# A change to a kernel

A Trainium2 kernel in raw Bass. Each change is traced through the code before it is run; then its result is given, and at the end why.

## The inputs

The reference program's inputs, by name, type and shape:

~~~text
L0_attn_x: float32 [8, 512, 128]
L0_attn_ln1_w: float32 [128]
L0_attn_Wq: float32 [128, 128]
L0_attn_Wk: float32 [128, 128]
L0_attn_Wv: float32 [128, 128]
L0_attn_rel_bias: float32 [32, 16]
L0_attn_scale: float32 [16]
L0_attn_Wo: float32 [128, 128]
L0_attn_ln2_w: float32 [128]
L0_attn_W1: float32 [128, 512]
L0_attn_W2: float32 [512, 128]
L0_ffn_router_w: float32 [8, 128]
L0_ffn_gate_w: float32 [8, 352, 128]
L0_ffn_up_w: float32 [8, 352, 128]
L0_ffn_down_w: float32 [8, 128, 352]
~~~

## The kernel

This version passes the check below. Parts that the changes do not touch are left out, as marked.

~~~python
from contextlib import ExitStack
import numpy as np
import concourse.bass as bass
from concourse import mybir
ALU = mybir.AluOpType
ACT = mybir.ActivationFunctionType
AX = mybir.AxisListType.X
F32 = mybir.dt.float32
BF16 = mybir.dt.bfloat16
I32 = mybir.dt.int32
P = 128
# ... lines 12 to 18 stand in the diff
NU = UNITS * GROUPS
LN_EPS = 1e-5
# ... lines 21 to 23 left out
PE_AT = (dict(val=1, turn0=4, turn1=8, xt=-5, qk0=-4, qk1=-2, rx=3, logits=4, vsum=1, o0=3, o1=3, yt=5, wo=6, zt=7, h0=8, h1=9, h2=10, h3=10, ffn_a=12, ffn=13, count=6, peel00=5, peel01=6, peel10=9, peel11=10),
    dict(rx=0, logits=1, vsum=0, count=3, o0=1, o1=2, yt=3, wo=5, zt=6, h0=7, h1=7, h2=7, h3=7, ffn_a=8, ffn=8))
ACT_AT = (dict(val=2, seed=1, xt=-6, qk0=-5, qk1=-2, out0=12, out1=1, rx=2, rexp=6, yt=4, ysq=12, zt=7, h0=8, h1=9, h2=10, h3=10, xb2=3, part0=4, half0=4, last0=6, part1=8, half1=9, last1=10, xar=-7, xa=1),
    dict(out1=0, rx=0, xb2=2, rexp=3, yt=4, zt=6, ysq=6, h0=6, h1=6, h2=7, h3=7, xa=3))
DVE_AT = (dict(norm0=-3, norm1=1, norm2=1, lg=2, top2=3, top2b=3, vsum=0, o0=1, o1=1, wo=4, ffn=13, astat=13, place=5, place2=6, tab0=6, tab1=6, tab2=9, ln=16, xstat=16, xb=19),
    dict(lg=1, top2=1, top2b=2, vsum=0, place=3, place2=3, tab0=4, tab1=17, tab2=21, o0=1, o1=2, wo=5, ffn=8, astat=9, ln=12, xstat=13, xb=15))
POOL_AT = (dict(far=9, yroot=11, aroot=14, xroot=19, sc0=5, sc1=10, sc2=13, sc3=17, sc4=22, sc5=22, sc6=23, sc7=23),
    dict(yroot=6, aroot=9, xroot=9, sc0=0, sc1=5, sc2=8, sc3=10, sc4=11, sc5=11, sc6=11, sc7=11))
# ... lines 32 to 38 stand in the diff
ROUTE_USES = ("rx", "logits", "count")
def bucket_starts(buckets, max_distance):
# ... lines 41 to 44 left out
    of = np.where(d < exact, d, np.minimum(big, buckets - 1))
    return [int(d[np.argmax(of >= r)]) for r in range(exact, buckets)]
def block_kernel(nc, x_d, ln1_d, wq_d, wk_d, wv_d, rel_d, scale_d, wo_d, ln2_d, w1_d, w2_d,
                 router_d, gate_d, up_d, down_d, out_d):
    NB, S, D = x_d.shape
    BUCKETS, H = rel_d.shape
    DH = D // H
    HID = w1_d.shape[1]
    E, I, _ = gate_d.shape
# ... lines 54 to 56 left out
    HC = HID // P
# ... lines 58 to 62 left out
    WEXP = 2 * I + len(IC) * P
    starts = bucket_starts(BUCKETS, 128)
    assert (S, D, DH, T, H) == (512, P, 8, 4, 16)
    UNUSED = STILES - 2 * NTOK // P
    LAST_ROW = DUMMY + (UNUSED - 1) * P
    assert UNUSED <= E
    slots_d = nc.dram_tensor("slots", [E * REGION + E * P, ROW], F32)
# ... lines 70 to 78 stand in the diff
        def sem(name):
            return ctx.enter_context(nc.semaphore(name))
# ... lines 81 to 83 left out
        arena = sb("arena", [P, WALL0 + E * WEXP])
        KS = arena[:, 0:4096].bitcast(BF16).rearrange("p (h t) -> p h t", h=H)
        QS = arena[:, 4096:8192].bitcast(BF16).rearrange("p (h t) -> p h t", h=H)
        TAB = arena[:, 8192:14336].rearrange("p (h c) -> p h c", h=H)
        V2 = [arena[:, at:at + 2048].rearrange("p (t c) -> p t c", t=T) for at in (WALL0, 14336)]
        V2F = [arena[:, at:at + 1024].rearrange("p (t c) -> p t c", t=2) for at in (WALL0 + 2048, 16384)]
        EB = [arena[:, 17408 + 1024 * u:17408 + 1024 * (u + 1)] for u in range(UNITS)]
        PP = arena[:, WALL0 + 3072:WALL0 + 4608].bitcast(BF16).rearrange("p (m c s) -> p m c s", m=2, c=3)
        QK = arena[:, WALL0 + 4608:WALL0 + 5632].rearrange("p (t c) -> p t c", t=T)
        SQ = arena[:, WALL0 + 5632:WALL0 + 6656].rearrange("p (t c) -> p t c", t=T)
        XAR = arena[:, WALL0 + 6656:WALL0 + 7168].rearrange("p (t c) -> p t c", t=T)
        XART = arena[:, WALL0 + 7168:WALL0 + 7680]
        WALL = arena[:, WALL0:WALL0 + E * WEXP]
        assert E * WEXP >= 7680
        WQKV = sb("WQKV", [P, 3 * D])
        WO = sb("WO", [P, D])
        W1 = sb("W1", [P, HID])
        W2 = sb("W2", [P, HC, D])
        RT = sb("RT", [P, E])
        LNW = sb("LNW", [P, 2])
        SCB = sb("SCB", [P, H])
        IDN = sb("IDN", [P, P])
        NIB = sb("NIB", [P, P], BF16)
        TRI = sb("TRI", [P, P])
        ONES = sb("ONES", [P, P])
# ... lines 109 to 115 left out
        XSUM = sb("XSUM", [P, NB])
# ... lines 117 to 120 left out
        YN = sb("YN", [P, T, D])
        YT = sb("YT", [P, S])
        Y = sb("Y", [P, T, D])
        VROW = sb("VROW", [1, D])
        ZT = sb("ZT", [P, S])
        H1T = sb("H1T", [P, HC, S])
# ... lines 127 to 137 left out
        XB = [XBA[:, r] for r in range(2)]
        XBT = sb("XBT", [P, S])
        R = 2 * T
# ... lines 141 to 156 left out
        NTE = sb("NTE", [P, E], I32)
        NTF = sb("NTF", [P, 4, E])
# ... lines 159 to 168 stand in the diff
        SCM = sb("SCM", [P, 2, max(FIRST, EARLY - FIRST, STILES - EARLY), E])
        XGA = sb("XGA", [P, INNER * ROW])
        YSA = sb("YSA", [P, INNER * D])
        XGB = arena[:, 8192:8192 + (RING - INNER) * ROW]
        YSB = arena[:, 8192 + (RING - INNER) * ROW:8192 + (RING - INNER) * (ROW + D)]
# ... lines 174 to 176 left out
        WST = [a[:, 512 * k:512 * (k + 1)] for a, n in ((YSA, 2), (XGA, 2), (WSX, 3)) for k in range(n)]
        NST = len(WST)
# ... lines 179 to 181 left out
        WSEL = [arena[:, 2 * I * r:2 * I * (r + 1)] for r in range(4)]
        MOE0 = 4 * 2 * I
        XGT = [arena[:, MOE0 + P * r:MOE0 + P * (r + 1)] for r in range(2)]
        SGB = [arena[:, MOE0 + 2 * P + NIC * P * r:MOE0 + 2 * P + NIC * P * (r + 1)] for r in range(2)]
# ... lines 186 to 192 stand in the diff
        x_in = [sem(f"x_in{i}") for i in range(4)]
        w_in = sem("w_in")
        rel_in = sem("rel_in")
        w2_in = sem("w2_in")
        const_rdy = sem("const_rdy")
        wq_rdy = sem("wq_rdy")
# ... lines 199 to 206 stand in the diff
        var_rdy = sem("var_rdy")
        rseed_rdy = sem("rseed_rdy")
# ... lines 209 to 266 left out
        assert EARLY * P <= 2 * (NTOK - 2 * S) - E * (P - 1)
        assert FIRST * P <= 2 * (NTOK - 4 * S) - E * (P - 1)
        block = ctx.enter_context(nc.Block())
        x_v = x_d.rearrange("b (i p) d -> p (b i) d", p=P)
        out_v = out_d.rearrange("b (i p) d -> p (b i) d", p=P)
        N_W, N_REL, N_W2 = 5, 3, 4
# ... lines 273 to 278 stand in the diff
                          key=PE_AT[body >= NB].get)
        def use1(body, k):
            return sum(len(uses(c)) for c in range(body)) + uses(body).index(k)
        def bank1(body, k):
            return M1S[use1(body, k) % 2]
# ... lines 284 to 289 left out
        def due(v, b, n):
            c, r = divmod(NU * b + n - v, NU)
# ... lines 292 to 294 left out
        FY = [arena[:, 1024 * r:1024 * (r + 1)].rearrange("p (k t d) -> p k t d", k=2, t=T) for r in range(NB)]
        SUMS = [SC[:, 0, 0:512], SC[:, 0, 512:1024], SC[:, 1, 0:512], SC[:, 1, 512:1024], M0[:, :], OA[:, :], M1S[0][:, :], M1S[1][:, :]]
# ... lines 297 to 335 left out
        def mul_first(eng, g, u):
            e = EB[u].rearrange("p (j c) -> p j c", j=2)
            h0 = col(g, 2 * u)
            tab = TAB[:, h0:h0 + 3:2, :].rearrange("p j (a c) -> p j a c", a=3)[:, :, 0:3:2, :]
            v = e[:, :, 0:256].rearrange("p j (a c) -> p j a c", a=2)
            return eng.tensor_tensor(v, v, tab, ALU.mult)
        def mul_mid(eng, g, u):
            e = EB[2 + u].rearrange("p (j c) -> p j c", j=2)
            h0 = col(g, 2 * u)
# ... lines 345 to 347 left out
        def store(sp, b):
            if b in OUT_POOL:
                sp.wait_ge(f_out[1], OUT_POOL.index(b) + 1)
            else:
                sp.wait_ge(f_out[0], OUT_VECTOR.index(b) + 1)
# ... lines 353 to 358 left out
        def lots_at(b, n):
            u = NU * b + n
            first, second = NU * (NB - 2) + WEIGHTS_AT[0], NU * (NB - 1) + WEIGHTS_AT[1]
# ... lines 362 to 370 left out
        def _(sp):
# ... lines 372 to 374 left out
            with nc.allow_non_contiguous_dma(reason="small vectors"):
# ... lines 376 to 379 left out
                sp.dma_start(RB[:, :], rel_d.rearrange("r h -> h r")).then_inc(rel_in, 16)
                sp.dma_start(SCP[:, :], scale_d.rearrange("(h a) -> h a", a=1)).then_inc(rel_in, 16)
                sp.dma_start(NWB[:, 0:H], bass.AP(scale_d.tensor, scale_d.offset, [[0, P], [1, H]])).then_inc(rel_in, 16)
# ... lines 383 to 386 left out
                sp.dma_start(RT[:, :], router_d.rearrange("e h -> h e")).then_inc(w2_in, 16)
# ... lines 388 to 404 stand in the diff
                    sp.wait_ge(wt_full, i - NST + 1)
# ... lines 406 to 412 left out
            def stack(b):
# ... lines 414 to 421 left out
                def rows(h0, n, done):
                    at = 2 * r * 3 * P * S + h0 * S
                    sp.wait_ge(parts_out[0], 16 * (b + 1))
                    for c in range(3):
                        sp.dma_start(QS[24 * c:24 * c + 24, h0:h0 + n, :],
                                     bass.AP(parts_d, at + c * P * S, [[H * S, DH], [0, 3], [1, n * S]])
                                     ).then_inc(done, 16)
                    sp.wait_ge(parts_out[1], 16 * (b + 1))
                    for c in range(3):
                        sp.dma_start(KS[24 * c:24 * c + 24, h0:h0 + n, :],
                                     bass.AP(parts_d, at + 3 * P * S, [[H * S, DH], [P * S, 3], [1, n * S]])
                                     ).then_inc(done, 16)
                for half in range(2):
                    if b == NB - 1 and half:
                        for i in range(NHI, NHI + 4):
                            stage(i)
                    if b > 0:
                        sp.wait_ge(qk_done, NU * (b - 1) + NU // 2 * (half + 1))
# ... lines 440 to 446 stand in the diff
            sp.wait_ge(dummy_rdy, 2)
# ... lines 448 to 453 left out
            def load(s, r, it):
# ... lines 455 to 461 left out
                sp.dma_start(XG[r][:, :], slots_d.ap()[bass.ds(row, P), :]).then_inc(xg_in[r], 16)
# ... lines 463 to 466 left out
            for s in range(EARLY):
# ... lines 468 to 474 left out
                if PADS_AT <= s < PADS_AT + E:
                    row = sp.value_load(PADI[0:1, s - PADS_AT:s - PADS_AT + 1], min_val=0, max_val=DUMMY)
                    e = s - PADS_AT
                    sp.dma_start(slots_d.ap()[bass.ds(row, P), :], pads_d.ap()[P * e:P * (e + 1), :]).then_inc(pad_out, 16)
# ... lines 479 to 494 left out
        def _(pe):
# ... lines 496 to 501 left out
            def turn4(bank, src):
# ... lines 503 to 511 stand in the diff
                turn4(M0, XAR).then_inc(m0_full, 1)
            def pre_qk(b, i):
                take0(b, 1 + i)
                if b == 0 and i == 0:
                    pe.wait_ge(wq_rdy, 1)
                for k in range(2):
                    t = 2 * i + k
                    mm = pe.matmul(M0[:, 2 * D * k:2 * D * (k + 1)], XART[:, P * t:P * (t + 1)], WQKV[:, 0:2 * D], start=True, stop=True)
                mm.then_inc(m0_full, 1)
            def pre_val(b):
                take0(b, 3)
                for t in range(T):
                    mm = pe.matmul(M0[:, D * t:D * (t + 1)], XART[:, P * t:P * (t + 1)], WQKV[:, 2 * D:3 * D], start=True, stop=True)
                mm.then_inc(m0_full, 1)
            def pre_turn(b, m):
                take0(b, 4 + m)
                pe.wait_ge(qk_norm, b + 1)
                for t in range(T):
# ... lines 530 to 542 stand in the diff
                    pe.wait_ge(nib_rdy, 1)
# ... lines 544 to 551 stand in the diff
                    pe.wait_ge(kq_first, 16 * 6)
                elif u == 0 and (g % 2 == 0 or b == 0 and g == 1):
                    pe.wait_ge(kq_in[g // 2], 16 * 6 * (b + 1))
                s = SC[:, n % 2, :]
                if u < 2:
                    for i in range(2):
                        h = HG * g + 2 * u + i
                        mm = pe.matmul(s[:, 512 * i:512 * i + 512], KS[0:ROWS, h, 0:P], QS[0:ROWS, h, :], start=True, stop=True)
                elif u < 4:
                    for i in range(2):
                        h = HG * g + 2 * (u - 2) + i
                        pe.matmul(s[:, 512 * i:512 * i + 384], KS[0:ROWS, h, P:2 * P], QS[0:ROWS, h, P:4 * P], start=True, stop=True)
                        mm = pe.matmul(s[:, 512 * i + 384:512 * i + 512], KS[0:ROWS, h, 3 * P:4 * P], QS[0:ROWS, h, 3 * P:4 * P],
                                       start=True, stop=True)
                else:
                    for i in range(4):
                        h = HG * g + i
                        mm = pe.matmul(s[:, 256 * i:256 * i + 256], KS[0:ROWS, h, 2 * P:3 * P], QS[0:ROWS, h, 2 * P:4 * P],
                                       start=True, stop=True)
                mm.then_inc(qk_done, 1)
            def pv(b, g, vals, t, q0, n, probs, first=False, last=False):
                for j in range(4):
                    h = col(g, j)
                    mm = pe.matmul(OA[32 * j:32 * j + 32, q0:q0 + n], vals[:, t, 32 * h:32 * h + 32], probs(j),
# ... lines 576 to 604 left out
            def ffn(body, tiles):
# ... lines 606 to 608 left out
                for t in tiles:
                    for c in range(HC):
                        mm = pe.matmul(M1[:, P * t:P * (t + 1)], H1T[:, c, P * t:P * (t + 1)], W2[:, c, :],
                                       start=c == 0, stop=c == HC - 1)
                return mm
            def on_m1(body, k):
# ... lines 615 to 617 left out
                if k in ("o0", "o1"):
                    pe.wait_ge(o_out, 2 * b + 2)
                    for i in range(2):
                        t = 2 * int(k[1]) + i
                        for bank in range(2):
                            mm = pe.transpose(M1[:, 256 * i + P * bank:256 * i + P * (bank + 1)],
                                              OS[:, bank, P * t:P * (t + 1)], IDN[:, :])
                elif k == "vsum":
                    mm = pe.matmul(M1[0:1, 0:P], XSUM[:, b:b + 1], WQKV[:, 2 * D:3 * D], start=True, stop=True)
                elif k == "yt":
                    pe.wait_ge(yn_rdy, b + 1)
                    mm = turn4(M1, YN)
                elif k == "wo":
# ... lines 631 to 633 left out
                    for t in range(T):
                        mm = pe.matmul(M1[:, P * t:P * (t + 1)], YT[:, P * t:P * (t + 1)], WO[:, :], start=True, stop=True)
                elif k == "zt":
                    pe.wait_ge(*drained(body, "wo"))
                    mm = turn4(M1, Y)
                elif k in ("h0", "h1", "h2", "h3"):
# ... lines 640 to 643 left out
                    mm = pe.matmul(M1[:, :], W1[:, P * c:P * (c + 1)], ZT[:, :], start=True, stop=True)
                elif k == "ffn":
                    mm = ffn(body, range(T // 2, T))
                elif k == "rx":
                    pe.wait_ge(xb_rdy, b + 1)
                    for t in range(T):
                        mm = pe.transpose(M1[:, P * t:P * (t + 1)], XB[b % 2][:, t, 0, 0:D], IDN[:, :])
                elif k == "logits":
                    pe.wait_ge(*drained(body, "rx"))
                    for t in range(T):
                        mm = pe.matmul(M1[:, E * t:E * (t + 1)], XBT[:, P * t:P * (t + 1)], RT[:, :], start=True, stop=True)
                else:
                    pe.wait_ge(route_m, b // 2 + 1)
                    pe.matmul(M1[:, 0:R * E], TRI[:, :], MM[:, :, :].rearrange("p t e -> p (t e)"), start=True, stop=False,
                              skip_group_check=True)
                    for t in range(R):
                        mm = pe.matmul(M1[:, E * (t + 1):E * (R + 1)], ONES[:, :],
                                       MM[:, t, :].unsqueeze(1).broadcast_to([P, R - t, E]), start=False, stop=t == R - 1,
                                       skip_group_check=True)
                mm.then_inc(full1(body, k)[0], 1)
            def weights(i):
# ... lines 665 to 669 left out
                for j, (kind, a, c) in enumerate(lots[i]):
                    i0, k = IC[c] if kind == "d" else (P * j, P)
                    mm = pe.transpose(M0[0:k, P * j:P * (j + 1)], WST[i % NST][:, i0:i0 + k], IDN[:, :])
                mm.then_inc(wt_full, 1)
            def xt(s, r, nload):
                pe.wait_ge(xg_in[r % RING], nload)
                pe.wait_ge(xt_rdy, s)
                pe.transpose(M0[:, 0:P], XG[r % RING][:, 0:D], IDN[:, :]).then_inc(xt_full, 1)
            def gu(s, r):
# ... lines 679 to 681 left out
                for m in range(2):
                    for c, (i0, n) in enumerate(IC):
                        mm = pe.matmul(SC[0:n, r % 2, 512 * m + P * c:512 * m + P * (c + 1)], WSEL[s % 4][:, I * m + i0:I * m + i0 + n],
                                       XGT[r % 2], start=True, stop=True)
                    mm.then_inc((gate_full, up_full)[m], 1)
            def down(s, r, off):
# ... lines 688 to 690 left out
                for c, (i0, n) in enumerate(IC):
                    mm = pe.matmul(OA[:, 0:P], HTB[r % 2][0:n, P * c:P * (c + 1)],
                                   WALL[0:n, bass.ds(off + 2 * I + P * c, P)], start=c == 0, stop=c == NIC - 1)
                mm.then_inc(y_full, 1)
# ... lines 695 to 703 left out
            def early(s):
                if s == 0:
                    pe.wait_ge(table_rdy, 1)
                    pe.wait_ge(exp_done, NU * NB)
                    pe.wait_ge(wt_free, NWT)
                    pe.wait_ge(xg_in[0], 16)
                    pe.transpose(M0[:, 0:P], XG[0][:, 0:D], IDN[:, :]).then_inc(xt_full, 1)
                if s == 1:
                    pe.wait_ge(o_out, 2 * NB)
                if s == FIRST:
                    pe.wait_ge(table_rdy, 2)
                step(s, s % RING, s // RING)
            pe.wait_ge(const_rdy, 1)
            keep_busy(9)
            pre_xt(0)
            keep_busy(2)
            for i in range(2):
# ... lines 721 to 738 stand in the diff
                at = PE_AT[b >= NB]
                for n in positions(b):
# ... lines 741 to 746 stand in the diff
                            pv23(*before)
                        if u == 2 and b < NB or n == 0 and b == NB:
# ... lines 749 to 753 left out
                    for m in range(2):
                        if 1 <= due(PRE[f"turn{m}"], b, n) < NB:
                            pre_turn(due(PRE[f"turn{m}"], b, n), m)
                        for k in range(2):
                            if 1 <= due(PRE[f"peel{m}{k}"], b, n) < NB:
                                peel(due(PRE[f"peel{m}{k}"], b, n), m, k)
                    if 2 <= due(PRE["xt"], b, n) < NB:
                        pre_xt(due(PRE["xt"], b, n))
                    for i in range(2):
                        if 2 <= due(PRE[f"qk{i}"], b, n) < NB:
                            pre_qk(due(PRE[f"qk{i}"], b, n), i)
# ... lines 765 to 777 left out
            for b in BY_TENSOR:
                pe.wait_ge(yt_in[b], 16)
                for k in range(2):
                    mm = pe.matmul(SUMS[b], IDN[:, :], FY[b][:, k, :, :].rearrange("p t d -> p (t d)"), start=k == 0, stop=k == 1)
                mm.then_inc(sum_full, 1)
        @block.scalar
        def _(act):
            def exp_unit(b, n):
                u = n % UNITS
                act.wait_ge(qk_done, NU * b + n + 1)
# ... lines 788 to 790 left out
                act.activation(EB[u], SC[:, n % 2, :], ACT.Exp).then_inc(exp_done, 1)
            def pre_copy(b, k):
                act.wait_ge(m0_full, USES0 * b + k + 1)
                if k == 0:
                    act.activation(XART[:, :], M0[:, :], ACT.Copy, accum_out=XSUM[:, b:b + 1]).then_inc(m0_free, 1)
                    return
                if k < 3:
                    if k == 1 and b >= 1:
                        act.wait_ge(ss_rdy, b)
                    ts = slice(2 * (k - 1), 2 * k)
                    act.activation(QK[:, ts, :], M0[:, :], ACT.Copy)
                    act.activation(SQ[:, ts, :], M0[:, :], ACT.Square).then_inc(m0_free, 1)
                    return
                if b == 0:
                    act.wait_ge(v2_const, 2)
                if b >= 2:
                    act.wait_ge(pv_done, 12 * (b - 1))
                v2 = V2[b % 2].rearrange("p t (n s) -> p t n s", s=64)
                v = M0[:, :].rearrange("p (t n a d) -> p t n a d", t=T, a=2, d=DH)
                act.activation(v2[:, :, :, 0:8], v[:, :, :, 0, :], ACT.Copy)
                act.activation(v2[:, :, :, 48:56], v[:, :, :, 1, :], ACT.Copy).then_inc(m0_free, 1)
            def root_seeds(b):
# ... lines 813 to 817 left out
                act.activation(RSQ[:, :], RSQ[:, :], ACT.Exp, scale=-0.5).then_inc(seed_rdy, 1)
            def x_seeds(k):
# ... lines 820 to 824 left out
                act.activation(RSR[:, :, n0:n1], RSR[:, :, n0:n1], ACT.Exp, scale=-0.5).then_inc(rseed_rdy, 1)
# ... lines 826 to 850 left out
            def out_bank(b, bank):
                act.wait_ge(pv_done, 12 * b + 6 * (bank + 1))
                if b > 0:
                    act.wait_ge(*full1(b, "o1"))
                act.activation(OS[:, bank, :], OA[:, :], ACT.Copy).then_inc(o_out, 1)
            def evac(body, k):
                act.wait_ge(*full1(body, k))
                dst, func = {"yt": (YT[:, :], ACT.Copy), "zt": (ZT[:, :], ACT.Copy),
                             "rx": (XBT[:, :], ACT.Copy)}.get(k) or (H1T[:, int(k[1]), :], ACT.Relu)
# ... lines 860 to 863 left out
            def silu(s, r):
                act.wait_ge(gate_full, s + 1)
                for k, c0, c1 in CHUNKS:
                    ins = act.activation(SGB[r % 2][0:k, c0:c1], SC[0:k, r % 2, c0:c1], ACT.Silu)
                ins.then_inc(sg_rdy, 1)
            def evac_y(s, r):
                act.wait_ge(y_full, s + 1)
                act.activation(YS[r % RING], OA[:, 0:P], ACT.Copy, scale=XG[r % RING][:, D:D + 1]).then_inc(ys_rdy, 1)
            def step(s, r):
                if s + 1 < STILES:
                    evac_x(s + 1, r + 1)
                if s < STILES:
# ... lines 876 to 885 stand in the diff
            xar(0)
# ... lines 887 to 904 stand in the diff
                for n in positions(b):
                    for i in lots_at(*divmod(NU * b + n - 1, NU)):
                        act.wait_ge(wt_full, i + 1)
                        if i == NHI:
                            act.wait_ge(pv_done, 3 * GROUPS * (NB - 1))
# ... lines 910 to 919 stand in the diff
                        pre_copy(due(PRE["val"], b, n), 3)
                    for m in range(2):
                        if 1 <= due(PRE[f"part{m}"], b, n) < NB:
                            first_part(due(PRE[f"part{m}"], b, n), m)
                        if 1 <= due(PRE[f"half{m}"], b, n) < NB:
                            second_part(due(PRE[f"half{m}"], b, n), m)
# ... lines 926 to 929 left out
                    for k, name in enumerate(("xt", "qk0", "qk1")):
                        if 2 <= due(PRE[name], b, n) < NB:
                            pre_copy(due(PRE[name], b, n), k)
# ... lines 933 to 954 left out
                    if b % 2 and b >= 3 and n == at["rexp"]:
                        act.wait_ge(route_d, (b - 1) // 2)
                        act.activation(EX[:, :, :], EX[:, :, :], ACT.Exp).then_inc(route_e, 1)
# ... lines 958 to 964 left out
            def final_seeds(q):
# ... lines 966 to 969 left out
                act.activation(y, y, ACT.Exp, scale=-0.5).then_inc(f_seed, 1)
# ... lines 971 to 989 left out
        def _(dve):
            steps = [0]
            def link(ins):
                steps[0] += 1
                ins.then_inc(dve_step, 1)
                dve.wait_ge(dve_step, steps[0])
# ... lines 996 to 1030 left out
            link(dve.tensor_scalar(RB[:, :], RB[:, :], SCP[:, 0:1], None, ALU.mult))
            dve.memset(CMW, 0.0)
            dve.memset(BR[:, 0:P + 1], NEG)
            exact = BUCKETS // 2
            dve.tensor_copy(BR[:, P + 1:P + exact], RB[:, 1:exact])
            ends = starts[1:] + [2 * P]
            for r in range(exact, BUCKETS):
                a, z = starts[r - exact], ends[r - exact]
                last = dve.tensor_copy(BR[:, P + a:P + z], RB[:, r:r + 1].broadcast_to([H, z - a]))
            link(last)
# ... lines 1041 to 1048 stand in the diff
                                       SQ[:, :, :].rearrange("p t c -> p (t c)").rearrange("p (g d h) -> p g h d", d=DH, h=H), AX, ALU.add))
                dve.tensor_scalar(SS[:, :], SS[:, :], KQ_EPS, None, ALU.add).then_inc(ss_rdy, 1)
            def norm_roots(b):
# ... lines 1052 to 1057 left out
                dve.tensor_tensor(rs[:, :, 0, :], rs[:, :, 0, :], SCB[:, :].unsqueeze(1).broadcast_to([P, T, H]), ALU.mult
                                  ).then_inc(rs_rdy, 1)
            def norm_apply(b):
                dve.wait_ge(rs_rdy, b + 1)
                rs = RSQ[:, :].rearrange("p (t m h) -> p t m h", t=T, m=2)
                for t in range(T):
                    v = QK[:, t, :].rearrange("p (m d h) -> p m d h", m=2, h=H)
                    last = dve.tensor_tensor(v, v, rs[:, t].unsqueeze(2).broadcast_to([P, 2, DH, H]), ALU.mult)
                last.then_inc(qk_norm, 1)
            def mul(b, n):
                g, u = divmod(n, UNITS)
                heads = slice(col(g, 0), col(g, 3) + 1, 2)
# ... lines 1070 to 1074 left out
                elif u == 4:
                    e = EB[4].rearrange("p (j c) -> p j c", j=4)
                    dve.tensor_tensor(e, e, TAB[:, heads, P:3 * P], ALU.mult).then_inc(mul_dve, 1)
            def post(body, k):
# ... lines 1079 to 1081 left out
                if k in ("o0", "o1"):
# ... lines 1083 to 1089 left out
                    if k == "o1":
                        dve.wait_ge(*drained(body, k))
                        dve.tensor_copy(YN[0:1, 0, :], VROW[0:1, :]).then_inc(yn_rdy, 1)
# ... lines 1093 to 1128 left out
            def second_best(b):
# ... lines 1130 to 1132 left out
                dve.tensor_tensor(EX[:, :, E], MX[:, 1, :], MX[:, 0, :], ALU.subtract).then_inc(route_d, 1)
# ... lines 1134 to 1194 left out
            def select(s):
                if s in (FIRST, EARLY):
                    dve.wait_ge(table_rdy, 2 if s == FIRST else 3)
                dve.tensor_copy(WSEL[s % 4], WALL[:, bass.ds(weights_offset(dve, s), 2 * I)]).then_inc(wsel_rdy, 1)
# ... lines 1199 to 1209 left out
            for i in range(2, 4):
                dve.wait_ge(x_in[i], 16)
# ... lines 1212 to 1228 stand in the diff
            dve.tensor_copy(TB[:, :], EROW[:, :])
            ones_at_first(0)
            PRE = DVE_AT[0]
            if PRE["norm0"] < 0:
                norm_sums(1)
# ... lines 1234 to 1242 stand in the diff
                        mul(b, n)
                    if 1 <= due(PRE["norm0"], b, n) < NB:
# ... lines 1245 to 1321 left out
            def moments(b):
                if b in BY_TENSOR:
                    dve.wait_ge(sum_full, BY_TENSOR.index(b) + 1)
                elif b in BY_POOL:
                    dve.wait_ge(f_sum, BY_POOL.index(b) + 1)
# ... lines 1327 to 1357 left out
        def _(pool):
            steps = [0]
            def link(ins):
                steps[0] += 1
                ins.then_inc(pool_step, 1)
                pool.wait_ge(pool_step, steps[0])
            pool.memset(IDN[:, :], 0.0)
# ... lines 1365 to 1368 left out
            pool.iota(EROW[:, :], pattern=[[REGION, E]], base=0, channel_multiplier=0, allow_small_or_imprecise_dtypes=True)
            pool.iota(REV[:, :, :], pattern=[[0, R], [-1, E]], base=E, channel_multiplier=0, allow_small_or_imprecise_dtypes=True)
            link(pool.iota(SIO[:, :], pattern=[[1, STILES]], base=0, channel_multiplier=0, allow_small_or_imprecise_dtypes=True))
            pool.affine_select(out=IDN[:, :], in_=IDN[:, :], compare_op=ALU.not_equal, fill=1.0, base=0,
                               pattern=[[-1, P]], channel_multiplier=1)
            pool.affine_select(out=TRI[:, :], in_=TRI[:, :], compare_op=ALU.is_gt, fill=0.0, base=0,
                               pattern=[[1, P]], channel_multiplier=-1)
            link(pool.memset(NIB[:, :], 0.0))
            pool.affine_select(out=NIB[:, :], in_=NIB[:, :], compare_op=ALU.not_equal, fill=-1.0, base=0,
# ... lines 1378 to 1383 stand in the diff
                pool.memset(v[:, :, :, 8:16], 1.0)
                pool.memset(v[:, :, :, 56:64], 1.0).then_inc(v2_const, 1)
            pool.wait_ge(v2_const, 2)
            for k, v in enumerate(PADV):
                link(pool.memset(v, 0.0))
                pool.iota(v[:, :, D + 1].bitcast(I32), pattern=[[P, E]], base=2 * NTOK + k * E * P, channel_multiplier=1
                          ).then_inc(dummy_rdy, 1)
# ... lines 1391 to 1397 stand in the diff
                    last = pool.tensor_tensor(V2F[b % 2][:, t, :].rearrange("p (h s) -> p h s", h=H),
                                              V2[b % 2][:, t, :].rearrange("p (h s) -> p h s", h=H),
                                              CF[:, :].unsqueeze(2).broadcast_to([P, H, 32]), ALU.mult)
# ... lines 1401 to 1404 left out
            def scatter(b, t):
                r = b % 2
                if t == 0:
                    pool.wait_ge(xb2_rdy, b + 1)
                    pool.wait_ge(xb_rdy, b + 1)
                    pool.iota(XB[r][:, :, :, D + 1].bitcast(I32), pattern=[[1, T], [T, 2]], base=2 * S * b,
                              channel_multiplier=2 * T).then_inc(dest_rdy, 1)
# ... lines 1412 to 1430 left out
            for b in range(NB + 2):
                at = POOL_AT[b >= NB]
                for n in positions(b):
                    g, u = divmod(n, UNITS)
                    if b < NB and (u == 3 or u == 1 and not takes(b, g)):
                        pool.wait_ge(exp_done, NU * b + n + 1)
# ... lines 1437 to 1497 left out
def kernel(**inputs):
# ... lines 1499 to 1502 left out
    for name in _INS:
        a = np.ascontiguousarray(inputs[name])
        arrays[f"in_{name}"] = a
        args.append(nc.dram_tensor(f"in_{name}", a.shape, mybir.dt.from_np(a.dtype), kind="ExternalInput").ap())
# ... lines 1507 to 1511 left out
~~~

## The check

Each version is built for the chip and then run in the instruction-level simulator with its race detector on. The run must end, and the outputs must be finite and agree with the reference within bounds. A version can fail by a data race, a semaphore race, a deadlock, NaN or inf, wrong values, a read of memory that it has not written, or a refusal by the build. The simulator fills memory that was never written with NaN and refuses most reads of bytes that still belong to an earlier tile.

## Change 1, to the kernel above

~~~diff
--- before.py
+++ after.py
@@ -12,7 +12,6 @@
 NEG = -1.0e30
 RING = 16
 INNER = 8
-COPIES = 16
 ROWS = 72
 UNITS = 5
 GROUPS = 4
@@ -32,7 +31,7 @@
 WEIGHTS_AT = (14, 3)
 FIRST = 24
 EARLY = 40
-TABLE_AT = 5
+TABLE_AT = (0, 1, 2, 3, 6, 7)
 PADS_AT = 32
 STEPS = 16
 M1_USES = ("rx", "logits", "vsum", "o0", "o1", "yt", "wo", "zt", "h0", "h1", "h2", "h3", "ffn", "count")
@@ -70,9 +69,9 @@
     pads_d = nc.dram_tensor("pads", [E * P, ROW], F32)
     ytok_d = nc.dram_tensor("ytok", [2 * NTOK + 2 * E * P, D], F32)
     parts_d = nc.dram_tensor("parts", [2, 2, 3, P, S], BF16)
-    PITCH = 3 * P + COPIES + 1
-    toe_d = nc.dram_tensor("toe", [H, COPIES, PITCH], F32)
-    cfar_d = nc.dram_tensor("cfar", [H, 1], F32)
+    toe_d = nc.dram_tensor("toe", [H, 3 * P], F32)
+    TW = 2 * P + 3 * P // 4
+    assert starts[-1] <= P
     with ExitStack() as ctx:
         def sb(name, shape, dt=F32):
             return ctx.enter_context(nc.sbuf_tensor(name, shape, dt))
@@ -159,10 +158,13 @@
         SIO = sb("SIO", [P, STILES])
         SRF = sb("SRF", [P, 2, STILES])
         SRI = sb("SRI", [P, 2, STILES], I32)
-        rows = EB[UNITS - 1][0:H, :]
-        BR, CMR, RB = rows[:, 0:3 * P], rows[:, 3 * P:4 * P], rows[:, 4 * P:4 * P + BUCKETS]
-        CMW = EB[UNITS - 1][:, 3 * P:4 * P]
-        GM, SCP = rows[:, 5 * P:5 * P + 1], rows[:, 5 * P + 1:5 * P + 2]
+        yw, ynw = (a[:, :, :].rearrange("p a b -> p (a b)") for a in (Y, YN))
+        BR, CMR, RB = yw[0:H, 0:3 * P], yw[0:H, 3 * P:4 * P], ynw[0:H, 0:BUCKETS]
+        CMW = yw[:, 3 * P:4 * P]
+        GM, SCP = ynw[0:H, P:P + 1], ynw[0:H, P + 1:P + 2]
+        h1w = H1T[:, :, :].rearrange("p a b -> p (a b)")
+        TOE = h1w[:, 0:4 * TW].rearrange("p (h x) -> p h x", h=4)
+        FLIP = h1w[:, 4 * TW:4 * TW + P]
         CF = sb("CF", [P, H])
         WRAW = OS[:, :, :].rearrange("p a b -> p (a b)")[:, 0:3 * D]
         W1R = OS[:, :, :].rearrange("p a b -> p (a b)")[:, 3 * D:3 * D + HID]
@@ -186,7 +188,6 @@
         HTB = [arena[:, MOE0 + 2 * P + NIC * P * (2 + r):MOE0 + 2 * P + NIC * P * (3 + r)] for r in range(2)]
         assert MOE0 + 2 * P + 4 * NIC * P <= 8192
         SC = ctx.enter_context(nc.psum_tensor("SC", [P, 2, 1024], F32))
-        CMB = SC[:, :, :].rearrange("p a b -> p (a b)").rearrange("p (h c) -> p h c", h=H)
         OA = ctx.enter_context(nc.psum_tensor("OA", [P, 512], F32))
         M0 = ctx.enter_context(nc.psum_tensor("M0", [P, 512], F32))
         M1S = [ctx.enter_context(nc.psum_tensor(f"M1{r}", [P, 512], F32)) for r in range(2)]
@@ -199,8 +200,9 @@
         bias_rows = sem("bias_rows")
         bias_dram = sem("bias_dram")
         bias_in = [sem("bias_in0"), sem("bias_in1")]
-        cm_full = sem("cm_full")
-        tab_raw = sem("tab_raw")
+        flip_rdy = sem("flip_rdy")
+        cf_full, cf_rdy = sem("cf_full"), sem("cf_rdy")
+        tab_full = sem("tab_full")
         tab_exp = sem("tab_exp")
         tab_rdy = sem("tab_rdy")
         v2_const = sem("v2_const")
@@ -273,6 +275,17 @@
         HX = NT // 4
         HG = H // GROUPS
         USES0 = 6
+        TABS = H * 3 * P // 512
+        TAB_BANKS = [SC[:, k // 2, 512 * (k % 2):512 * (k % 2 + 1)] for k in range(4)] + [M1S[k % 2][:, :] for k in range(TABS - 4)]
+        TABF = arena[:, 8192:8192 + H * 3 * P]
+        def table_parts(k):
+            at, parts = 512 * k, []
+            while at < 512 * (k + 1):
+                h, c = divmod(at, 3 * P)
+                n = min(P if c < P else 3 * P - c, 512 * (k + 1) - at)
+                parts.append((h, c, n, at - 512 * k))
+                at += n
+            return parts
         def uses(body):
             return sorted((k for k in M1_USES if (body % 2 and 3 <= body <= NB + 1 if k == "count" else
                                                   2 <= body <= NB + 1 if k in ROUTE_USES else 1 <= body <= NB)),
@@ -388,17 +401,11 @@
                 sp.dma_start(WO[:, :], wo_d).then_inc(w2_in, 16)
             sp.wait_ge(bias_rows, 1)
             with nc.allow_non_contiguous_dma(reason="broadcasts"):
-                sp.dma_start(toe_d.ap()[:, :, 0:3 * P], BR.unsqueeze(1).broadcast_to([H, COPIES, 3 * P])).then_inc(bias_dram, 16)
-                sp.dma_start(cfar_d.ap(), BR[:, 3 * P - 1:3 * P]).then_inc(bias_dram, 16)
-                sp.wait_ge(bias_dram, 32)
-                sp.dma_start(CF[:, :], bass.AP(cfar_d, 0, [[0, P], [1, H]])).then_inc(bias_in[0], 16)
-            def load_bias(half):
-                h0 = H // 2 * half
-                for k in range(0, P, COPIES):
-                    sp.dma_start(TAB[k:k + COPIES, h0:h0 + H // 2, P:3 * P],
-                                 bass.AP(toe_d, P - k + h0 * PITCH * COPIES, [[PITCH - 1, COPIES], [PITCH * COPIES, H // 2], [1, 2 * P]])
-                                 ).then_inc(bias_in[half], 16)
-            load_bias(0)
+                sp.dma_start(toe_d.ap(), BR).then_inc(bias_dram, 16)
+                sp.wait_ge(bias_dram, 16)
+                for i in range(4):
+                    sp.dma_start(TOE[32 * i:32 * i + 32, :, :],
+                                 bass.AP(toe_d, 4 * i * 3 * P + 1, [[1, 32], [3 * P, 4], [1, TW]])).then_inc(bias_in[i // 2], 16)
             wrows = [w.rearrange("e i h -> (e i) h").rearrange("(n p) h -> p n h", p=P) for w in (gate_d, up_d)]
             def stage(i):
                 if i >= NST:
@@ -440,7 +447,6 @@
                     if b == 0 and half == 0:
                         rows(0, HG, kq_first)
                         rows(HG, HG, kq_in[0])
-                        load_bias(1)
                     else:
                         rows(2 * HG * half, 2 * HG, kq_in[half])
             stack(0)
@@ -503,9 +509,9 @@
                 for t in range(T):
                     mm = pe.transpose(bank[:, P * t:P * (t + 1)], src[:, t, :], IDN[:, :])
                 return mm
-            def keep_busy(n, bank=M1S[1]):
+            def keep_busy(n, bank=OA):
                 for _ in range(n):
-                    pe.matmul(bank[:, 0:2 * P], IDN[:, :], IDN[:, :].unsqueeze(1).broadcast_to([P, 2, P]), start=True, stop=True)
+                    pe.matmul(bank[:, 2 * P:4 * P], IDN[:, :], IDN[:, :].unsqueeze(1).broadcast_to([P, 2, P]), start=True, stop=True)
             def pre_xt(b):
                 take0(b, 0)
                 pe.wait_ge(xar_rdy, b + 1)
@@ -530,13 +536,31 @@
                     mm = pe.matmul(M0[:, P * t:P * (t + 1)], QK[:, t, D * m:D * (m + 1)], IDN[:, :], is_transpose=True,
                                    start=t == 0, stop=True, skip_group_check=True)
                 mm.then_inc(m0_full, 1)
-            def spread_cm(h0, h1):
-                if h0 == 0:
-                    pe.wait_ge(bias_rows, 1)
-                for h in range(h0, h1):
-                    mm = pe.matmul(CMB[:, h, :], IDN[:, h:h + 1].broadcast_to([P, P]), CMW, start=True, stop=True)
-                if h1 == H:
-                    mm.then_inc(cm_full, 1)
+            def far_bias():
+                pe.wait_ge(bias_rows, 1)
+                pe.matmul(OA[:, 0:H], BR[:, 3 * P - 1:3 * P].broadcast_to([H, P]), IDN[0:H, 0:H], start=True, stop=True).then_inc(cf_full, 1)
+            def table_max(k):
+                first = True
+                for h, c, n, at in table_parts(k):
+                    if c < P:
+                        for j in range(4):
+                            pe.matmul(TAB_BANKS[k][32 * j:32 * j + 32, at:at + n], IDN[:, h:h + 1].broadcast_to([P, 32]), CMW,
+                                      start=first, stop=False, skip_group_check=True)
+                        first = False
+            def table_rows(k, i):
+                if k % 6 == 0 and i == 0:
+                    if k == 0:
+                        pe.wait_ge(flip_rdy, 1)
+                    pe.wait_ge(bias_in[k // 6], 32)
+                parts = table_parts(k)
+                h, c, n, at = parts[i]
+                x = c if c < P else c - P
+                for j in range(4):
+                    mm = pe.matmul(TAB_BANKS[k][32 * j:32 * j + 32, at:at + n], FLIP[:, 32 * (h // 4):32 * (h // 4) + 32],
+                                   TOE[:, h % 4, 96 - 32 * j + x:96 - 32 * j + x + n],
+                                   start=False, stop=i == len(parts) - 1, skip_group_check=True)
+                if i == len(parts) - 1:
+                    mm.then_inc(tab_full, 1)
             def peel(b, m, k):
                 pe.wait_ge((part1_rdy, part2_rdy)[k], 2 * b + m + 1)
                 if b == 0 and m == 0 and k == 0:
@@ -544,8 +568,8 @@
                 pe.matmul(M0[:, :], NIB[:, :], PP[:, m, k, :], start=False, stop=True, skip_group_check=True).then_inc(rest_full, 1)
             def scores(b, n):
                 g, u = divmod(n, UNITS)
-                if NU * b + n == 0:
-                    pe.wait_ge(tab_raw, 1)
+                if b == 0 and n < 2:
+                    pe.wait_ge(tab_exp, 2 * n + 2)
                 if NU * b + n >= 2:
                     pe.wait_ge(exp_done, NU * b + n - 1)
                 if b == 0 and n == 0:
@@ -721,18 +745,34 @@
                 pre_qk(0, i)
                 keep_busy(2)
             pre_val(0)
-            keep_busy(10)
-            for m in range(2):
-                pre_turn(0, m)
-                spread_cm(6 * m, 6 * m + 2)
-                for k in range(2):
-                    peel(0, m, k)
-                    spread_cm(6 * m + 2 * k + 2, 6 * m + 2 * k + 4)
-            spread_cm(12, H)
+            keep_busy(9)
+            far_bias()
+            pre_turn(0, 0)
+            for k in range(0, 3):
+                table_max(k)
+            peel(0, 0, 0)
+            for k in range(3, 6):
+                table_max(k)
+            peel(0, 0, 1)
+            table_rows(0, 0)
+            table_rows(0, 1)
+            pre_turn(0, 1)
+            table_rows(0, 2)
+            table_rows(1, 0)
+            peel(0, 1, 0)
+            table_rows(1, 1)
+            table_rows(1, 2)
+            peel(0, 1, 1)
+            for k in (2, 3):
+                for i in range(3):
+                    table_rows(k, i)
             pre_xt(1)
-            for i in range(2):
-                keep_busy(2)
-                pre_qk(1, i)
+            for i in range(3):
+                table_rows(4, i)
+            pre_qk(1, 0)
+            for i in range(3):
+                table_rows(5, i)
+            pre_qk(1, 1)
             keep_busy(2)
             PRE = PE_AT[0]
             for b in range(NB + 2):
@@ -741,6 +781,12 @@
                     g, u = divmod(n, UNITS)
                     if b < NB:
                         scores(b, n)
+                    if b == 0 and n in TABLE_AT:
+                        k = TABS // 2 + TABLE_AT.index(n)
+                        pe.wait_ge(tab_exp, k - 1)
+                        table_max(k)
+                        for i in range(3):
+                            table_rows(k, i)
                     before = (b, g - 1) if g else (b - 1, GROUPS - 1)
                     if 0 <= before[0] < NB and (b < NB or before[0] == NB - 1 and b == NB and g == 0):
                         if u == 1 and b < NB or n == 0 and b == NB:
@@ -876,10 +922,9 @@
                     silu(s, r)
                 if s >= 1:
                     evac_y(s - 1, r - 1)
-            def exp_table(half):
-                act.wait_ge(tab_raw, half + 1)
-                tab = TAB[:, H // 2 * half:H // 2 * (half + 1), :]
-                act.activation(tab, tab, ACT.Exp).then_inc(tab_exp, 1)
+            def exp_table(k):
+                act.wait_ge(tab_full, k + 1)
+                act.activation(TABF[:, 512 * k:512 * (k + 1)], TAB_BANKS[k], ACT.Exp).then_inc(tab_exp, 1)
             PRE = ACT_AT[0]
             act.preload_act_table_set("natural_log_exp_and_others")
             x_seeds(0)
@@ -887,18 +932,22 @@
             for k in range(4):
                 pre_copy(0, k)
             root_seeds(0)
+            act.wait_ge(cf_full, 1)
+            act.activation(CF[:, :], OA[:, 0:H], ACT.Exp).then_inc(cf_rdy, 1)
             for m in range(2):
                 first_part(0, m)
                 if m == 1:
                     x_seeds(1)
                 second_part(0, m)
                 third_part(0, m)
-            act.wait_ge(bias_in[0], 16 * (P // COPIES + 1))
-            act.activation(CF[:, :], CF[:, :], ACT.Exp).then_inc(tab_exp, 1)
             xar(1)
-            for k in range(2):
-                pre_copy(1, k)
-            exp_table(0)
+            for k in range(3):
+                exp_table(k)
+            pre_copy(1, 0)
+            exp_table(3)
+            exp_table(4)
+            pre_copy(1, 1)
+            exp_table(5)
             pre_copy(1, 2)
             for b in range(NB + 2):
                 at = ACT_AT[b >= NB]
@@ -910,10 +959,10 @@
                             for m in range(2):
                                 act.wait_ge(parts_out[m], 16 * NB)
                         copy_lot(act.copy, i)
-                    if b == 0 and n == TABLE_AT + 1:
-                        exp_table(1)
                     if b < NB:
                         exp_unit(b, n)
+                    if b == 0 and n in TABLE_AT:
+                        exp_table(TABS // 2 + TABLE_AT.index(n))
                     if 1 <= due(PRE["seed"], b, n) < NB:
                         root_seeds(due(PRE["seed"], b, n))
                     if 1 <= due(PRE["val"], b, n) < NB:
@@ -1041,8 +1090,8 @@
             link(dve.tensor_reduce(GM[:, :], BR[:, P + 1:3 * P], AX, ALU.max))
             link(dve.tensor_scalar(BR[:, P + 1:3 * P], BR[:, P + 1:3 * P], GM[:, 0:1], None, ALU.subtract))
             dve.memset(CMR[:, 0:1], 0.0)
-            dve.tensor_tensor_scan(CMR[:, 1:P], BR[:, P + 1:2 * P], BR[:, P + 1:2 * P], NEG, ALU.max, ALU.max
-                                   ).then_inc(bias_rows, 1)
+            link(dve.tensor_tensor_scan(CMR[:, 1:P], BR[:, P + 1:2 * P], BR[:, P + 1:2 * P], NEG, ALU.max, ALU.max))
+            dve.tensor_scalar(CMR, CMR, -1.0, None, ALU.mult).then_inc(bias_rows, 1)
             def norm_sums(b):
                 dve.wait_ge(m0_free, USES0 * b + 3)
                 link(dve.tensor_reduce(SS[:, :].rearrange("p (g h) -> p g h", h=H),
@@ -1212,17 +1261,10 @@
                 x_moments(HX * i, HX * (i + 1))
             x_variances(T, NT)
             x_roots(1, T, NT)
-            def raw_table(half, cm):
-                heads = slice(H // 2 * half, H // 2 * (half + 1))
-                dve.wait_ge(bias_in[half], 16 * (P // COPIES + 1 - half))
-                dve.tensor_tensor(TAB[:, heads, 0:P], TAB[:, heads, P:2 * P], cm[:, heads, 0:P], ALU.subtract).then_inc(tab_raw, 1)
             def ones_at_first(half):
-                dve.wait_ge(tab_exp, half + 2)
+                dve.wait_ge(tab_exp, TABS // 2 * (half + 1))
                 dve.memset(TAB[0:1, H // 2 * half:H // 2 * (half + 1), 0:1], 1.0).then_inc(tab_rdy, 1)
                 dve.wait_ge(tab_rdy, half + 1)
-            dve.wait_ge(cm_full, 1)
-            link(dve.tensor_copy(TAB[:, H // 2:H, 0:P], CMB[:, H // 2:H, :]))
-            raw_table(0, CMB)
             dve.wait_ge(w2_in, 16 * N_W2)
             dve.tensor_scalar(W1[:, :], W1R, LNW[:, 1:2], None, ALU.mult).then_inc(wq_rdy, 1)
             dve.wait_ge(const_rdy, 1)
@@ -1234,9 +1276,7 @@
             for b in range(NB + 2):
                 at = DVE_AT[b >= NB]
                 for n in positions(b):
-                    if b == 0 and n == TABLE_AT:
-                        raw_table(1, TAB)
-                    if b == 0 and n == TABLE_AT + 3:
+                    if b == 0 and n == TABLE_AT[-1] + 2:
                         ones_at_first(1)
                     if b < NB and (n % UNITS in (0, 2, 4) or n % UNITS == 1 and takes(b, n // UNITS)):
                         dve.wait_ge(exp_done, NU * b + n + 1)
@@ -1378,6 +1418,10 @@
                                pattern=[[-1, P]], channel_multiplier=1).then_inc(nib_rdy, 1)
             pool.wait_ge(nib_rdy, 1)
             pool.memset(IDLE[:, :], 0.0).then_inc(const_rdy, 1)
+            link(pool.memset(FLIP, 0.0))
+            pool.affine_select(out=FLIP.rearrange("p (i m) -> p i m", m=32), in_=FLIP.rearrange("p (i m) -> p i m", m=32),
+                               compare_op=ALU.not_equal, fill=1.0, base=-31, pattern=[[-32, 4], [1, 32]], channel_multiplier=1
+                               ).then_inc(flip_rdy, 1)
             for r in range(2):
                 link(pool.memset(V2[r][:, :, :], 0.0))
                 v = V2[r].rearrange("p t (n s) -> p t n s", s=64)
@@ -1391,7 +1435,7 @@
             def far_values(b):
                 pool.wait_ge(m0_free, USES0 * b + 4)
                 if b == 0:
-                    pool.wait_ge(tab_exp, 1)
+                    pool.wait_ge(cf_rdy, 1)
                 if b >= 2:
                     pool.wait_ge(pv_done, 12 * (b - 1))
                 for t in range(2):
~~~

### Trace

1. The diff in order.
   - `COPIES` goes. `TABLE_AT` becomes a tuple. `toe_d` shrinks to [16, 384], `TW` = 256 + 96 = 352, and `cfar_d` goes.
   - `BR`, `CMR`, `CMW` move from `EB[4]` to `Y`; `RB`, `GM`, `SCP` move to `YN`; `TOE` and `FLIP` are laid over `H1T`.
   - `CMB` goes. Semaphores `flip_rdy`, `cf_full`, `cf_rdy`, `tab_full` arrive; `cm_full` and `tab_raw` go.
   - `TAB_BANKS`, `TABF` and `table_parts` are new.
   - SP issues one `toe_d` store and four `TOE` loads on `bias_in[0]` and `bias_in[1]`; `load_bias` goes.
   - PE: `keep_busy` moves to `OA`; `far_bias`, `table_max`, `table_rows` are added; `scores` waits on `tab_exp`.
   - ACT: `exp_table(k)` reads PSUM, and `CF` comes from `OA`.
   - DVE: `CMR` is negated, `raw_table` goes, `ones_at_first` has new counts.
   - Pool: `FLIP` is built, and `far_values` waits on `cf_rdy`.

2. Pieces of the table. `TABS` = 16*384/512 = 12. For k=0, `table_parts` gives (h0,c0,128,at 0), (h0,c128,256,at 128), (h1,c0,128,at 384). For k=1: (h1,128,256,0), (h2,0,128,256), (h2,128,128,384). For k=2: (h2,256,128,0), (h3,0,128,128), (h3,128,256,256). The pattern repeats every 1536 columns, so k=11 also has three parts and `range(3)` is right. Six pieces cover eight heads, matching `k // 6`.

3. Does accumulation in one bank lose a partial sum? In k=0, h0's four matmuls, j=0..3, use `start=first` and clear all four quadrants. Then `first` is False, so h1's maxima land on clear bits and overwrite. `table_rows` uses `start=False`: it adds on the c<128 columns and overwrites on the others. That is the Trainium skill's PSUM rule of one `first_mm` per bank and quadrant, with the remaining columns disjoint. Closed.

4. Are the indices right? `FLIP` is filled where p - 31 - 32i + m = 0, so p = 32i + 31 - m. `TOE[32i+q, hh, x]` holds toe[4i+hh, 1+q+x]. Output row 32j+m reads q = 31-m at 96-32j+x, giving toe index 128-(32j+m)+x. The old load had P-k, minus one per row, plus x: the same. The largest local x is 96+255 = 351 < 352, and the largest toe index is 1+31+351 = 383. The negated maximum is added where the old code subtracted it. Values agree.

5. Does the negation read `CMR` too early? The scan is now inside `link`, which waits for it before `tensor_scalar` reads `CMR`. `bias_rows` moves to the negation, ahead of both PE's read and SP's store. Closed by `link(dve.tensor_tensor_scan(`.

6. `far_bias` and `keep_busy` on `OA`. ACT reads `OA[:, 0:H]` after `cf_full`. The next `keep_busy(2)` writes the same bank after `pre_qk(1, 1)`. Could they collide? ACT evaluates `CF` before `first_part(0, 0)`, and PE's `peel(0, 0, 0)` waits on `part1_rdy` from work queued behind it. The read is finished by then.

7. Bank reuse. `scores` n=0 waits for `tab_exp` 2 (SC banks 0, 1) and n=1 for 4 (banks 2, 3). For k=6, `TAB_BANKS[6]` is `M1S[0]`, last holding k=4; the wait is k-1 = 5, so pieces 0..4 are read. For k=11 the wait is 10, covering k=9 in `M1S[1]`. ACT runs 0,1,2, copy, 3,4, copy, 5; PE issues rows 0..3, `pre_xt(1)`, 4, `pre_qk(1,0)`, 5. Neither waits on something the other queues later. In the loop, both do n=0's scores and exponent before piece 6. No cycle appears.

8. Readers of the finished table. `ones_at_first(0)` waits for 6 and `ones_at_first(1)` for 12, at n=9 after piece 11 is issued at n=7. How the head columns map through `col` is in lines left out. `H1T`, `Y` and `YN` have uses from body 1 onward, after the last table piece at b=0, n=7.

9. Who has written `TOE` when `table_rows` reads it? SP's loop:
   `sp.dma_start(TOE[32 * i:32 * i + 32, :, :], ...).then_inc(bias_in[i // 2], 16)`.
   i=0 and 1 write partitions 0..63 and bring `bias_in[0]` to 32. i=2 and 3 write partitions 64..127 and bring `bias_in[1]` to 32. PE waits with `pe.wait_ge(bias_in[k // 6], 32)`: for k=0 that is `bias_in[0]` alone; `bias_in[1]` is awaited only at k=6.

10. Does a piece with k<6 read only partitions 0..63? The operands are `FLIP[:, 32 * (h // 4):32 * (h // 4) + 32]` and `TOE[:, h % 4, ...]`, both with 128 partitions. For h=0, `FLIP` columns 0..31 are zero on partitions 32..127, so those rows carry zero weight. They are still read as the moving operand. At `table_rows(0, 0)` PE therefore reads `TOE[64:128, 0, 96:224]` (j=0), which DMAs 2 and 3 write.

11. Does another wait order this? Between the loads and that matmul PE passes `bias_rows`, `m0` handshakes, `qk_norm`, `part1_rdy`/`part2_rdy`, `nib_rdy`, `flip_rdy` and `bias_in[0]`. `bias_rows` precedes even the store to `toe_d`; the others in print, `bias_in[0]` apart, descend from x, q/k work and Pool. No printed line on any engine waits on `bias_in[1]` before k=6. Queue order does not help: DMAs 2 and 3 are issued after 0 and 1, and the Trainium skill's DMA page says completion is not FIFO per issuing engine and that only the semaphore's full count shows landing. The suspicion stays open: the write and the read are unordered.

12. What would the read return? If DMAs 2 and 3 are late, it meets memory that was never written, which holds the NaN fill and whose read is itself a failure of the check. If they have landed, which is plausible because `peel(0, 0, 1)` delays PE, values are right, but the missing order remains.

13. Weighing. The unordered access of step 10 holds on every schedule and stands in all six pieces of the first half; a read of unwritten memory needs unlucky timing. Index maths, accumulation and bank reuse hold. The forecast is a data race between the `TOE` loads for partitions 64..127 and PE's `table_rows` for k<6, with a read of unwritten memory as the lesser possibility.

Verdict before the run: it fails with a data race (chance of passing: 12 in 100).

### Result

The version failed with a data race.

~~~text
RaceCondition: Single-core race (core 0)
READ(H1T) without proper synchronization with prior op WRITE(H1T) that updates bias_in1 to 16, but this READ only waited on bias_in1 >= 0. The prior op is SDMA packets on HWDGE queue of SP (qSPDynamicHW) engines 0,1,2,3,4,5,6,7,8,9,10,11,12,13,14,15 (#19 on engine 0).
Prior Instruction I-73 :  SP DMACopy out=[dt.float32@H1T_set+131072:[[2048, 32], [352, 4], [1, 352]]] in=[dt.float32@toe_set+3073:[[1, 32], [384, 4], [1, 352]]] queue=qSPDynamicHW mode=Copy oob_is_err=True cce_op=AluOpType.bypass single_packet=False ant_dge_precooked=True  update:S[bias_in1]+=16
Current Instruction I-1602 :  PE Matmult wait:S[bias_in0]>=32 out=[dt.float32@SC_set:[[2048, 32], [1, 128]]] in=[dt.float32@H1T_set+96:[[2048, 128], [1, 128]], dt.float32@H1T_set+1408:[[2048, 128], [1, 32]]] start_tensor_calc=False stop_tensor_calc=False tile_size=(128, 32) tile_position=(0, 0) 
~~~

## Trying a fix

Steps 9 to 11 found this fault: I-73 is the load i=2 into partitions 64 to 95, raising `bias_in1`, while I-1602 waits on `bias_in0` alone yet reads 128 partitions. Before its first read, PE must wait for both counts; the operands and row tiles can stay.

~~~diff
--- before.py
+++ after.py
@@ -549,8 +549,8 @@
                         first = False
             def table_rows(k, i):
-                if k % 6 == 0 and i == 0:
-                    if k == 0:
-                        pe.wait_ge(flip_rdy, 1)
-                    pe.wait_ge(bias_in[k // 6], 32)
+                if k == 0 and i == 0:
+                    pe.wait_ge(flip_rdy, 1)
+                    for half in range(2):
+                        pe.wait_ge(bias_in[half], 32)
                 parts = table_parts(k)
                 h, c, n, at = parts[i]
~~~

Two loads raise each of `bias_in[0]` and `bias_in[1]` to 32, so every `TOE` partition has landed before `table_rows(0, 0)`, and all later pieces follow on PE. SP issues the four loads back to back with no wait between them, so the added wait should close no cycle. The remaining risk is a second fault behind the first, such as a reader of `TAB` or a use of M1 gated in left-out lines; the printed order favours a pass. Chance of passing: 80 in 100.

The patched version failed with a data race.

~~~text
PsumBankConflict: PSUM bank conflict (core 0): Activation READ(OA) and the earlier PE WRITE(OA) both use PSUM bank 4, partitions 0-31, and nothing orders them: the earlier instruction is PE instruction #2936 and engine Activation is only synchronized with PE instructions through #2926. Two engines may not access one 2048-byte PSUM bank within the same 32-partition quadrant at the same time, reads included and whether or not their bytes overlap (here partitions 0-127 on PE and 0-127 on Activation): the bank is one single-ported RAM per partition and the hardware does not arbitrate. On trn2 the NEFF runs to completion and NRT reports TRAINIUM_NC_ERROR_TYPE_PSUM_COLLISION (NRT_EXEC_COMPLETED_WITH_ERR, code 1004), a colliding read can return corrupted data and a colliding Activation or DVE write is mostly dropped; measured for every pairing of a PE write, an Activation read or write and a DVE read or write in one block, clean across quadrants and across banks. Order the two with a semaphore wait, or put them on different banks. (neuron-cc's scheduler fences such pairs, in a pass concours
~~~

### A second try, on top of the first

The first fault is gone, and one that it hid now shows. ACT reads `OA` while synchronized with PE only through #2926; PE write #2936, ten later, covers partitions 0-127 of the same bank. The message is cut and names neither call. A `pv` write covers 32 partitions and `far_bias` is ordered by `cf_full`, so the writer is likely a `keep_busy` call in left-out lines, perhaps behind the last `down`, whose result `evac_y` reads after `y_full` alone. Change 1 set this off by turning the default `bank=M1S[1]` into `bank=OA` for every caller that names no bank; columns 256 to 511 still share the bank. A repair restores default and columns. Only the printed `keep_busy(2)` after `pre_qk(1, 1)` needs `OA`, since `M1S[1]` then holds piece 5.

~~~diff
--- before.py
+++ after.py
@@ -510,7 +510,7 @@
                     mm = pe.transpose(bank[:, P * t:P * (t + 1)], src[:, t, :], IDN[:, :])
                 return mm
-            def keep_busy(n, bank=OA):
+            def keep_busy(n, bank=M1S[1]):
                 for _ in range(n):
-                    pe.matmul(bank[:, 2 * P:4 * P], IDN[:, :], IDN[:, :].unsqueeze(1).broadcast_to([P, 2, P]), start=True, stop=True)
+                    pe.matmul(bank[:, 0:2 * P], IDN[:, :], IDN[:, :].unsqueeze(1).broadcast_to([P, 2, P]), start=True, stop=True)
             def pre_xt(b):
                 take0(b, 0)
@@ -774,5 +774,5 @@
                 table_rows(5, i)
             pre_qk(1, 1)
-            keep_busy(2)
+            keep_busy(2, OA)
             PRE = PE_AT[0]
             for b in range(NB + 2):
~~~

Left-out callers write the bank they used in the passing kernel. The earlier printed calls write `M1S[1]` before `table_max(5)` starts it afresh, in PE order. The last call overwrites `OA[:, 0:H]`, but `pre_qk(1, 1)` has by then waited on M0 work that ACT does after its `CF` read. The risk is a left-out call during body 0, where `M1S[1]` now holds table pieces. Chance of passing: 85 in 100.

The patched version passed the check.

The run confirms that both patches together pass; the patched version was not run on a chip. It supports, without proving, the guess that a `keep_busy` call in left-out lines wrote `OA`. The patches cure both faults. They give up the start of the row matmuls of the first six pieces before all `TOE` loads land, and part of the move to `OA`. The restored columns were not tested alone.

## Why change 1 failed

Two rules decide. The waits that order an instruction behind the DMA loads of its operand must cover every byte that it reads of them, zero-weighted rows included; the first message shows it. Before the change, loads were split by heads over all 128 partitions, and `raw_table` waited for the half whose heads it read. The change split the loads by partitions, while the new matmul reads them all.

The second rule, stated in the second message, is that two engines may not use one PSUM bank in the same 32-partition quadrant unordered, even at disjoint columns. The default bank `M1S[1]` had kept `keep_busy` away from ACT's reads of `OA`. That a left-out caller met such a read is likely, borne out by the passing run.

On a chip the unordered `TOE` read is real, but late rows carry zero weight for k<6: finite stale bytes add nothing, while NaN or inf patterns would spoil the sums. What `H1T` holds beforehand is not settled (not run). A bank collision can corrupt the read and ends the run with an error status.

The trace in hindsight. Steps 9 to 11 decided the first fault, and the message confirms step 10. The second fault escaped the trace: step 6 followed `keep_busy` on `OA` only to the printed calls, although the new default also reaches any call in the left-out lines that names no bank. Step 13's word that bank reuse holds is therefore true only of the table banks, not of `OA`.

Step 8 rests on left-out uses of `H1T`, `Y` and `YN`, and step 11 on left-out waits; the first message settles step 11. Step 12's NaN is the simulator's fill, and its timing is a guess, not run.

To carry over. When a matmul selects rows by zero weights in a full-height stationary operand, check that its wait covers the loads of every partition that it reads, not only those with nonzero weight. When a change alters a helper's default bank, check every caller that takes the default against the other engines' accesses to that bank in the same quadrants, whatever columns they use: each pair needs an order.
